# A change to a kernel

A Trainium2 kernel in raw Bass. Each change is traced through the code before it is run; then its result is given, and at the end why.

## The inputs

From the reference program:

~~~python
kernel_name = 'mk_lm_tower_d1_tok_ids512_8183c3'
~~~

The reference program's inputs, by name, type and shape:

~~~text
x: int32 [8, 1024]
L0_tok_embed_matrix: float32 [50257, 512]
L0_attn_Wq: float32 [512, 64]
L0_attn_Wk: float32 [512, 64]
L0_attn_Wv: float32 [512, 512]
L0_attn_Wf: float32 [512, 64]
L0_attn_bf: float32 [64]
L0_attn_Wo: float32 [512, 512]
L0_attn_ln_g: float32 [512]
L0_attn_ln_b: float32 [512]
L0_attn_eslots: float32 [1, 32, 512]
L0_attn_Eq: float32 [512, 512]
L0_attn_Ek: float32 [512, 512]
L0_attn_Ev: float32 [512, 512]
L0_attn_Eo: float32 [512, 512]
L0_attn_know: float32 [1, 64, 512]
L0_attn_Sin: float32 [512, 512]
L0_attn_Sg_w: float32 [512, 512]
L0_attn_Sg_b: float32 [512]
L0_attn_So: float32 [512, 512]
L0_attn_C1w: float32 [512, 128]
L0_attn_C1b: float32 [128]
L0_attn_C2w: float32 [128, 3]
L0_attn_C2b: float32 [3]
L0_ffn_gate_w: float32 [8, 512]
L0_ffn_w1: float32 [8, 512, 128]
L0_ffn_b1: float32 [8, 128]
L0_ffn_w2: float32 [8, 128, 512]
L0_ffn_b2: float32 [8, 512]
L0_ffn_sw1: float32 [512, 512]
L0_ffn_sb1: float32 [512]
L0_ffn_sw2: float32 [512, 512]
L0_ffn_sb2: float32 [512]
~~~

## The kernel

This version passes the check below. Parts that the changes do not touch are left out, as marked.

~~~python
from contextlib import ExitStack
import concourse.bass as bass
from concourse import mybir
F32 = mybir.dt.float32
F32R = mybir.dt.float32r
I32 = mybir.dt.int32
ALU = mybir.AluOpType
ACT = mybir.ActivationFunctionType
AX = mybir.AxisListType
P = 128
T = 4
GT = T * P
LN_EPS = 1e-5
DEN_EPS = 1e-6
# ... lines 15 to 20 stand in the diff
    NSEQ, _, TILES = x_idx.shape
    D = emb.shape[1]
    KB = D // P
    M = Wq.shape[1]
    SE, SS = eslots.shape[1], know.shape[1]
    HD = P
    H = D // HD
    BOT = C1w.shape[1]
    NE, _, DF = w1.shape
    GPS = TILES // T
    assert GPS == 2 and M == 64 and H * SE == P and BOT == P and DF == P and D == GT
    WES = H * SE + SS
    Q_SCALE = float(M) ** -0.5
# ... lines 34 to 37 left out
    def split3(pe, o, wh, wl, mh, ml, start, stop):
        pe.matmul(o, wh, mh, start=start, stop=False)
        pe.matmul(o, wh, ml, start=False, stop=False)
        return pe.matmul(o, wl, mh, start=False, stop=stop)
    with ExitStack() as whole:
        bank = [whole.enter_context(nc.psum_tensor(f"bank{b}", [P, GT], F32)) for b in range(8)]
        ident = whole.enter_context(nc.sbuf_tensor("ident", [P, P], F32))
        half = whole.enter_context(nc.sbuf_tensor("half", [P, T], F32))
        pass_a(nc, locals())
        pass_b(nc, locals())
def pass_a(nc, e):
    (bank, ident, half, blocks, split3) = (e[n] for n in ("bank", "ident", "half", "blocks", "split3"))
    (NSEQ, TILES, D, KB, M, SE, SS, H, GPS, WES, Q_SCALE) = (
        e[n] for n in ("NSEQ", "TILES", "D", "KB", "M", "SE", "SS", "H", "GPS", "WES", "Q_SCALE"))
    x_idx, emb, h_mid = e["x_idx"], e["emb"], e["h_mid"]
    HS = H * SE
    with nc.cleanup_on_exit(), ExitStack() as ctx:
        def sb(name, shape, dt=F32):
# ... lines 56 to 62 stand in the diff
        wwo_h, wwo_l = sb("wwo_h", [P, KB, D], F32R), sb("wwo_l", [P, KB, D], F32R)
        wve_h, wve_l = sb("wve_h", [P, D], F32R), sb("wve_l", [P, D], F32R)
        know_hl = sb("know_hl", [P, D], F32R)
# ... lines 66 to 72 stand in the diff
        ones = sb("ones", [P, 1])
        causal = sb("causal", [P, P])
        prep_a(nc, e, locals())
        h = [sb(f"h{u}", [P, T, D]) for u in range(2)]
        idx = sb("idx", [P, TILES], I32)
        xn = sb("xn", [P, T, D])
        xT_h, xT_l = sb("xT_h", [P, KB, GT], F32R), sb("xT_l", [P, KB, GT], F32R)
        ef = sb("ef", [P, GT])
        dec = sb("dec", [P, GT])
        qk = sb("qk", [P, GT])
        mix1 = sb("mix1", [P, GT])
        am = sb("am", [P, GT])
        c1s = sb("c1s", [P, GT])
        gate_b, mix_b, xf_b = [ef, dec], [qk, mix1], [am, c1s]
        lraw = sb("lraw", [P, GT])
        carry = sb("carry", [P, 2])
# ... lines 89 to 92 left out
        zc = sb("zc", [M, GT])
# ... lines 94 to 98 left out
        v_h, v_l = sb("v_h", [P, 2, D], F32R), sb("v_l", [P, 2, D], F32R)
        nT_h, nT_l = v_h, v_l
        s_h, s_l = sb("s_h", [P, D], F32R), sb("s_l", [P, D], F32R)
        n = sb("n", [P, 2, D])
        mixT_h, mixT_l = sb("mixT_h", [P, KB, GT], F32R), sb("mixT_l", [P, KB, GT], F32R)
        sx = sb("sx", [P, T, WES])
        pr = sb("pr", [P, T, 2 * P])
        mE, mS = sb("mE", [P, T, H]), sb("mS", [P, T])
        rs = sb("rs", [P, T, H + 1])
        bn6, mv, var_e = sb("bn6", [P, T, 6]), sb("mv", [P, T, 2]), sb("var_e", [P, T])
        rstd, nmr = sb("rstd", [P, T]), sb("nmr", [P, T])
        nb6, nmv, nv = sb("nb6", [P, T, 6]), sb("nmv", [P, T, 2]), sb("nv", [P, T])
        nrs, nsc, nbi = sb("nrs", [P, T]), sb("nsc", [P, T]), sb("nbi", [P, T])
# ... lines 112 to 124 stand in the diff
        BY_POOL = dict(ln_var=1, ln_rstd=1, xn_rows=T, n_rstd=T, probs=3, xf=KB)
        BY_DMA = {**{f"h_in{t}": 1 for t in range(T)}, **{f"h_stored{t}": 1 for t in range(T)}}
        per = {**BY_PE, **BY_ACT, **BY_DVE, **BY_POOL, **BY_DMA}
        sem = {name: nc.alloc_semaphore("A_" + name) for name in per}
        idx_in = nc.alloc_semaphore("A_idx_in")
# ... lines 130 to 133 left out
        def wait(eng, name, g, k=0):
            eng.wait_ge(sem[name], at(name, g, k))
        unread = nc.alloc_semaphore("A_unread")
        def waits_end(eng):
            eng.sem_inc(unread, 1)
# ... lines 139 to 146 stand in the diff
                ("ret0", "mix_mul", 0), ("ret1", "mix_mul", 1), ("gate3", "gate", 3), ("ret2", "mix_mul", 2),
                ("ret3", "mix_mul", 3), ("out0", "h_out", 0), ("nT2", "nT_lo", 2), ("out1", "h_out", 1),
                ("nT3", "nT_lo", 3)]
        USES += [(f"so{t}", "h_so", t) for t in range(T)]
        USES += [(f"xT{t}", "xT_lo", t) for t in range(T)] + [("out2", "h_out", 2), ("out3", "h_out", 3)]
# ... lines 152 to 157 stand in the diff
        def bank_free(pe, use, g):
            i = place[use] - RING
            before, signal, k = USES[i]
            slot = g - 1 if i < 0 else g
            wait(pe, signal, slot + 1 if before.startswith("xT") else slot, k)
        def flat(t):
            return t.rearrange("p a b -> p (a b)")
# ... lines 165 to 188 left out
        def _(pool):
# ... lines 190 to 199 left out
            def ln_scale(g):
                wait(pool, "ln_stats", g, T - 1)
                wait(pool, "ln_rstd", g - 1)
                waits_end(pool)
                pool.tensor_scalar(var_e[:, :], mv[:, :, 1], LN_EPS, None, ALU.add).then_inc(sem["ln_var"], 1)
# ... lines 205 to 207 left out
            def ln_rows(g, u, tiles):
                wait(pool, "ln_bias", g)
                for t in tiles:
                    wait(pool, "xT_ps", g - 1, t)
                    waits_end(pool)
                    pool.tensor_scalar(xn[:, t, :], h[u][:, t, :], rstd[:, t:t + 1], nmr[:, t:t + 1],
                                       ALU.mult, ALU.add).then_inc(sem["xn_rows"], 1)
# ... lines 215 to 218 left out
            def body(g, u, i, last):
# ... lines 220 to 225 left out
                wait(pool, "small_ps", g)
                xf(g, 0)
                xf(g, 1)
                for t in range(T):
                    wait(pool, "n_var", g, t)
                    pool.tensor_tensor(nrs[:, t:t + 1], nv[:, t:t + 1], half[:, 0:1], ALU.pow).then_inc(sem["n_rstd"], 1)
                    if t == 0:
                        wait(pool, "rE_w", g)
                        wait(pool, "es_exp", g, 1)
                        wait(pool, "aT_ps", g - 1)
                        pool.tensor_tensor(
                            pr[:, :, 0:HS].rearrange("p t (h s) -> p t h s", h=H),
                            sx[:, :, 0:HS].rearrange("p t (h s) -> p t h s", h=H),
                            rs[:, :, 0:H].unsqueeze(3).to_broadcast([P, T, H, SE]), ALU.mult).then_inc(sem["probs"], 1)
                        for z in range(2):
                            pool.tensor_tensor(
                                pr[:, :, HS + z * SS:HS + (z + 1) * SS], sx[:, :, HS:WES],
                                rs[:, :, H:H + 1].to_broadcast([P, T, SS]), ALU.mult).then_inc(sem["probs"], 1)
# ... lines 244 to 249 left out
                for c in (2, 3):
                    wait(pool, "mix", g, c - 2)
                    xf(g, c)
            def xf(g, c):
                pool.tensor_tensor(xf_b[c % 2][:, :], xT_h[:, c, :].bitcast(F32), xT_l[:, c, :].bitcast(F32),
                                   ALU.add).then_inc(sem["xf"], 1)
            loop(pool, body)
        @block.scalar
        def _(act):
            credit(act, BY_ACT)
            def xT_hi(g):
                for t in range(T):
                    wait(act, "xT_ps", g, t)
# ... lines 263 to 265 left out
                    act.activation(xT_h[:, :, t * P:(t + 1) * P], ps(f"xT{t}")[:, :].rearrange("p (k n) -> p k n", k=KB),
                                   ACT.Copy).then_inc(sem["xT_hi"], 1)
            xT_hi(0)
            def nT_hi(g, t):
# ... lines 270 to 274 left out
                act.activation(nT_h[:, t % 2, :], ps(f"nT{t}")[:, :], ACT.Copy).then_inc(sem["nT_hi"], 1)
            def v_hi(g, t):
                wait(act, "v_ps", g, t)
                if t < 2:
                    wait(act, "out_ps", g - 1, t + 2)
                else:
# ... lines 281 to 299 stand in the diff
                wait(act, "k_dec", g)
# ... lines 301 to 309 stand in the diff
                act.activation(flat(kT_hl[:, :, :]), ps("kT")[:, :], ACT.Copy).then_inc(sem["kT_sb"], 1)
# ... lines 311 to 316 stand in the diff
                for t in range(2):
                    s_hi(g, t)
                    v_hi(g, t + 2)
                    n_rows(g, t)
# ... lines 321 to 325 left out
                act.activation(sT_h[:, :], ps("sT")[:, :], ACT.Copy).then_inc(sem["sT_hi"], 1)
                nT_hi(g, 1)
                wait(act, "aT_ps", g)
                act.activation(aT_h[:, :], ps("aT")[:, :], ACT.Copy).then_inc(sem["aT_hi"], 1)
# ... lines 330 to 341 left out
            def s_hi(g, t):
                wait(act, "state_ps", g, t)
                act.activation(s_h[:, :], state[:, :], ACT.Copy).then_inc(sem["s_hi"], 1)
            def n_rows(g, t):
# ... lines 346 to 350 left out
                act.activation(n[:, t % 2, :], ps(f"num{t}")[:, :], ACT.Identity, bias=nbi[:, t:t + 1],
                               scale=nsc[:, t:t + 1]).then_inc(sem["n_rows"], 1)
            def gate_sig(g, c):
                wait(act, "gate_ps", g, c)
                if c >= 2:
                    wait(act, "mix_mul", g, c - 2)
                act.activation(gate_b[c % 2][:, :], ps(f"gate{c}")[:, :], ACT.Sigmoid,
                               bias=sgb[:, c:c + 1]).then_inc(sem["gate"], 1)
            def mix_hi(g, c):
                wait(act, "mix", g, c)
                if c == 0:
                    wait(act, "so_ps", g - 1, T - 1)
                act.activation(mixT_h[:, c, :], mix_b[c % 2][:, :], ACT.Copy).then_inc(sem["mix_hi"], 1)
            loop(act, body)
        @block.tensor
        def _(pe):
            credit(pe, BY_PE)
            def xT(g, slot):
                for t in range(T):
# ... lines 370 to 374 left out
                    last.then_inc(sem["xT_ps"], 1)
            def by_feature(g, use, signal, wh, wl):
                bank_free(pe, use, g)
                for k in range(KB):
                    last = split3(pe, ps(use)[:, :], wh(k), wl(k), xT_h[:, k, :], xT_l[:, k, :], k == 0, k == KB - 1)
                last.then_inc(sem[signal], 1)
            def v_rows(g, t):
# ... lines 382 to 385 left out
                last.then_inc(sem["v_ps"], 1)
# ... lines 387 to 392 left out
            def out_rows(g, t):
                wait(pe, "nT_lo", g, t)
                bank_free(pe, f"out{t}", g)
                o = ps(f"out{t}")[:, :]
                cols = slice(t * P, (t + 1) * P)
                split3(pe, o, aT_h[:, cols], aT_l[:, cols], wve_h[:, :], wve_l[:, :], True, False)
                for k in range(KB):
                    blk = slice(k * P, (k + 1) * P)
                    last = split3(pe, o, nT_h[:, t % 2, blk], nT_l[:, t % 2, blk], wwo_h[:, k, :], wwo_l[:, k, :],
                                  False, k == KB - 1)
                last.then_inc(sem["out_ps"], 1)
# ... lines 404 to 422 stand in the diff
                for t in range(T):
                    last = pe.transpose(ps("kT")[:, t * P:(t + 1) * P], k_hl[:, t * P:(t + 1) * P].bitcast(F32), ident[:, :])
                last.then_inc(sem["kT_ps"], 1)
                wait(pe, "q_lo", g)
                bank_free(pe, "a", g)
                for t in range(T):
                    cols = slice(t * P, (t + 1) * P)
                    pe.matmul(ps("a")[:, cols], k_hl[:, cols], q2_h[:, cols], start=True, stop=False)
                    last = pe.matmul(ps("a")[:, cols], k_hl[:, cols], q2_l[:, cols], start=False, stop=True)
# ... lines 432 to 438 stand in the diff
                                     start=True, stop=True)
                last.then_inc(sem["small_ps"], 1)
                def gate(c):
                    blk = slice(c * P, (c + 1) * P)
                    by_feature(g, f"gate{c}", "gate_ps", lambda k: wsg_h[:, k, blk], lambda k: wsg_l[:, k, blk])
                def retrieved(c):
                    blk = slice(c * P, (c + 1) * P)
                    bank_free(pe, f"ret{c}", g)
# ... lines 447 to 450 left out
                for t in range(T):
# ... lines 452 to 458 left out
                    wait(pe, "kT_sb", g)
                    wait(pe, "v_lo", g, t)
# ... lines 461 to 475 left out
                wait(pe, "probs", g, 2)
# ... lines 477 to 496 left out
                wait(pe, "mix_lo", g, KB - 1)
# ... lines 498 to 510 left out
        def _(dve):
            credit(dve, BY_DVE)
            def done(ins, name):
                ins.then_inc(sem[name], 1)
            def ln_stats(g, u, tiles):
                for t in tiles:
                    wait(dve, f"h_in{t}", g)
                    if t == 0:
                        wait(dve, "ln_var", g - 1)
                        wait(dve, "ln_bias", g - 1)
                    done(dve.bn_stats(bn6[:, t, :], h[u][:, t, :]), "ln_bn")
                for t in tiles:
                    wait(dve, "ln_bn", g, t)
                    waits_end(dve)
                    done(dve.bn_aggr(mv[:, t, :], bn6[:, t, :]), "ln_stats")
            def ln_bias(g):
                wait(dve, "ln_rstd", g)
                wait(dve, "xn_rows", g - 1, T - 1)
                done(dve.scalar_tensor_tensor(nmr[:, :], mv[:, :, 0], -1.0, rstd[:, :], ALU.mult, ALU.mult), "ln_bias")
            def xT_lo(g):
                for t in range(T):
                    wait(dve, "xT_hi", g, t)
                    cols = slice(t * P, (t + 1) * P)
                    done(dve.tensor_tensor(xT_l[:, :, cols], ps(f"xT{t}")[:, :].rearrange("p (k n) -> p k n", k=KB),
                                           xT_h[:, :, cols].bitcast(F32), ALU.subtract), "xT_lo")
            def v_lo(g, t):
                wait(dve, "v_hi", g, t)
                done(dve.tensor_tensor(v_l[:, t % 2, :], ps(f"v{t}")[:, :], v_h[:, t % 2, :].bitcast(F32),
                                       ALU.subtract), "v_lo")
            def nT_lo(g, t):
# ... lines 541 to 582 stand in the diff
                for z in range(2):
                    done(dve.scalar_tensor_tensor(q2[z * M:(z + 1) * M, :], qk[0:M, :], Q_SCALE, dec[0:M, :], ALU.mult,
                                                  ALU.mult), "q_dup")
# ... lines 586 to 592 stand in the diff
                wait(dve, "z_sum", g)
                done(dve.tensor_copy(carry[0:M, 1:2], zc[:, GT - 1:GT]), "z_carry")
                wait(dve, "k_hi", g, 1)
                done(dve.tensor_tensor(k_hl[M:2 * M, :], kf[:, :], kh[:, :].bitcast(F32), ALU.subtract), "k_lo")
                wait(dve, "q_hi", g)
                done(dve.tensor_tensor(q2_l[:, :], q2[:, :], q2_h[:, :].bitcast(F32), ALU.subtract), "q_lo")
# ... lines 599 to 606 stand in the diff
                                       causal[:, :].unsqueeze(1).to_broadcast([P, T, P]), ALU.mult), "a_mask")
                v_lo(g, 1)
                wait(dve, "a_hi", g)
                done(dve.tensor_tensor(a_l[:, :], am[:, :], a_h[:, :].bitcast(F32), ALU.subtract), "a_lo")
                wait(dve, "es_exp", g, 1)
                done(dve.tensor_reduce(rs[:, :, 0:H], sx[:, :, 0:HS].rearrange("p t (h s) -> p t h s", h=H), AX.X,
                                       ALU.add), "es_sum")
                done(dve.tensor_reduce(rs[:, :, H], sx[:, :, HS:WES], AX.X, ALU.add), "es_sum")
                wait(dve, "es_sum", g, 1)
                done(dve.reciprocal(flat(rs[:, :, :]), flat(rs[:, :, :])), "es_rec")
                wait(dve, "small_ps", g)
                small = ps("small")[:, 0:4 * T].rearrange("p (t n) -> p t n", t=T)
                done(dve.tensor_tensor(lg[:, :, :], small[:, :, 0:3], c2b[:, :].unsqueeze(1).to_broadcast([P, T, 3]),
                                       ALU.add), "lg_add")
                done(dve.tensor_scalar(den[:, :], small[:, :, 3], DEN_EPS, None, ALU.add), "den_add")
                wait(dve, "lg_add", g)
                done(dve.tensor_reduce(lm[:, :], lg[:, :, :], AX.X, ALU.max), "lg_max")
                wait(dve, "den_add", g)
# ... lines 625 to 638 left out
                wait(dve, "es_rec", g)
# ... lines 640 to 712 left out
            def mix_mul(g, c):
                wait(dve, "ret_ps", g, c)
                wait(dve, "gate", g, c)
                if c >= 2:
                    wait(dve, "mix_lo", g, c - 2)
                done(dve.tensor_tensor(mix_b[c % 2][:, :], ps(f"ret{c}")[:, :], gate_b[c % 2][:, :], ALU.mult), "mix_mul")
            def mix(g, c):
                wait(dve, "mix_mul", g, c)
                wait(dve, "xg", g, c)
                done(dve.tensor_tensor(mix_b[c % 2][:, :], mix_b[c % 2][:, :], xf_b[c % 2][:, :], ALU.subtract), "mix")
            def mix_lo(g, c):
# ... lines 724 to 745 left out
def prep_a(nc, e, r):
    bank, ident, half, blocks = e["bank"], e["ident"], e["half"], e["blocks"]
    (D, KB, M, SE, SS, H, HD, HS, WES) = (r.get(n, e.get(n)) for n in ("D", "KB", "M", "SE", "SS", "H", "HD", "HS", "WES"))
    know_hl, ones = r["know_hl"], r["ones"]
    with nc.cleanup_on_exit(), ExitStack() as ctx:
        def sb(name, shape, dt=F32):
            return ctx.enter_context(nc.sbuf_tensor(name, shape, dt))
        def new(name):
            return nc.alloc_semaphore("PA_" + name)
        raw = {n: sb("raw_" + n, [P, KB, D]) for n in ("Eq", "Sin", "Ek", "Ev", "Eo", "Wo", "Wv", "Sg_w", "So")}
        raw_qkf, raw_c1 = sb("raw_qkf", [P, KB, 4 * M]), sb("raw_c1", [P, KB, P])
        raw_es, raw_kn = sb("raw_es", [SE, D]), sb("raw_kn", [P, D])
        EqT, SinT = sb("EqT", [P, H, D]), sb("SinT", [P, KB, D])
# ... lines 759 to 765 stand in the diff
        loads = {n: new("in_" + n) for n in ("Eq", "Sin", "Ek", "Ev", "Eo", "Wo", "Wv", "Sg_w", "So", "qkf", "c1", "es",
                                             "kn", "ln", "small")}
        zeroed, ident_ok, causal_ok = new("zeroed"), new("ident_ok"), new("causal_ok")
        small_T, small_sb = new("small_T"), new("small_sb")
        big_T, big_sb = new("big_T"), new("big_sb")
        heads, heads_sb = new("heads"), new("heads_sb")
        folded, folded_sb = new("folded"), new("folded_sb")
        lnb_sb, wo_row, wo_row_sb, wo_g = new("lnb_sb"), new("wo_row"), new("wo_row_sb"), new("wo_g")
        hi, lo = new("hi"), new("lo")
        kn_split, signed = new("kn_split"), new("signed")
# ... lines 776 to 785 stand in the diff
        def _(sp):
            sp.dma_start(raw_es[:, :], e["eslots"][0]).then_inc(loads["es"], 16)
            sp.dma_start(raw_kn[0:SS, :], e["know"][0]).then_inc(loads["kn"], 16)
# ... lines 789 to 795 stand in the diff
            for n in ("Eq", "Sin", "Wo", "Sg_w"):
                act.dma_start(raw[n][:, :, :], blocks(e[n])).then_inc(loads[n], 16)
            act.dma_start(raw_c1[:, :, :], blocks(e["C1w"])).then_inc(loads["c1"], 16)
            for j in range(2 * KB):
                act.wait_ge(big_T, j + 1)
                dst = (EqT if j < KB else SinT)[:, j % KB, :]
                act.activation(dst, bank[j % 4][:, :], ACT.Copy).then_inc(big_sb, 1)
# ... lines 803 to 817 stand in the diff
            for a, v in ((ident, 0.0), (one_mat, 1.0), (half, -0.5), (ones, 1.0), (vhT, 0.0)):
                pool.memset(a[:], v).then_inc(zeroed, 1)
            pool.wait_ge(zeroed, 5)
            pool.affine_select(out=ident[:, :], in_=ident[:, :], compare_op=ALU.not_equal, fill=1.0, base=0,
                               pattern=[[-1, P]], channel_multiplier=1).then_inc(ident_ok, 1)
            pool.affine_select(out=r["causal"][:, :], in_=one_mat[:, :], compare_op=ALU.is_ge, fill=0.0, base=0,
                               pattern=[[1, P]], channel_multiplier=-1).then_inc(causal_ok, 1)
            pool.dma_start(lng[:, :], e["ln_g"].rearrange("(k p) -> p k", p=P), allow_slow_non_contiguous=True).then_inc(loads["ln"], 16)
            pool.dma_start(lnb[:, :], e["ln_b"].rearrange("(k p) -> p k", p=P), allow_slow_non_contiguous=True).then_inc(loads["ln"], 16)
            pool.dma_start(r["c1b"][:, :], e["C1b"].rearrange("(p a) -> p a", a=1), allow_slow_non_contiguous=True).then_inc(loads["small"], 16)
# ... lines 828 to 836 stand in the diff
            pe.wait_ge(loads["es"], 16)
            for k in range(KB):
                last = pe.transpose(bank[4][:, k * SE:(k + 1) * SE], raw_es[:, k * P:(k + 1) * P], ident[0:SE, 0:SE])
            last.then_inc(small_T, 1)
            pe.wait_ge(loads["kn"], 32)
            for k in range(KB):
                last = pe.transpose(bank[5][:, k * SS:(k + 1) * SS], raw_kn[0:SS, k * P:(k + 1) * P], ident[0:SS, 0:SS])
            last.then_inc(small_T, 1)
            for j in range(2 * KB):
                n, blk = ("Eq", j) if j < KB else ("Sin", j - KB)
                pe.wait_ge(loads[n], 16)
# ... lines 848 to 853 left out
            for n, o in (("Ek", bank[4]), ("Ev", bank[5])):
                pe.wait_ge(loads[n], 16)
# ... lines 856 to 861 left out
            pe.wait_ge(loads["Wo"], 16)
# ... lines 863 to 877 left out
            pe.wait_ge(loads["Eo"], 16)
# ... lines 879 to 882 left out
        def _(dve):
            dve.memset(r["sign"][0:M, :], 1.0).then_inc(signed, 1)
            dve.memset(r["sign"][M:P, :], -1.0).then_inc(signed, 1)
            dve.wait_ge(small_T, 1)
            dve.tensor_copy(esT[:, :, :].rearrange("p k n -> p (k n)"), bank[4][:, 0:KB * SE]).then_inc(small_sb, 1)
            dve.wait_ge(small_T, 2)
            dve.tensor_copy(knT[:, :, :].rearrange("p k n -> p (k n)"), bank[5][:, 0:KB * SS]).then_inc(small_sb, 1)
            dve.wait_ge(loads["ln"], 32)
            dve.tensor_copy(lnb_w[:, :, :], lnb[:, :].unsqueeze(2).to_broadcast([P, KB, P])).then_inc(lnb_sb, 1)
# ... lines 892 to 898 left out
            dve.tensor_copy(r["bias_wo"][:, :], bank[0][:, :]).then_inc(wo_row_sb, 1)
            for k in range(KB):
                dve.tensor_scalar(raw["Wo"][:, k, :], raw["Wo"][:, k, :], lng[:, k:k + 1], None, ALU.mult).then_inc(wo_g, 1)
            dve.wait_ge(loads["kn"], 32)
            dve.tensor_copy(know_hl[0:SS, :], raw_kn[0:SS, :]).then_inc(kn_split, 1)
            dve.tensor_copy(kn_hi[SS:P, :], raw_kn[SS:P, :]).then_inc(kn_split, 1)
            dve.wait_ge(kn_split, 2)
            dve.tensor_tensor(know_hl[SS:P, :], raw_kn[SS:P, :], kn_hi[SS:P, :].bitcast(F32), ALU.subtract).then_inc(kn_split, 1)
            for n, (_, _, _, full, hi_t, lo_t) in enumerate(SPLITS):
                dve.wait_ge(hi, n + 1)
# ... lines 909 to 914 stand in the diff
    h_mid, out_g = e["h_mid"], e["out_g"]
    NS = e["sw1"].shape[1] // P
    NC = NS + NE
    KC = 32
    R1 = 3 * NE
    NBUF = 4
    with nc.cleanup_on_exit(), ExitStack() as ctx:
        def sb(name, shape, dt=F32):
            return ctx.enter_context(nc.sbuf_tensor(name, shape, dt))
        up_h, dn_h = sb("up_h", [P, NC, KB, P], F32R), sb("dn_h", [P, NC, D], F32R)
        with nc.sbuf_tensor("raw_up", [P, NC, KB, P], F32) as raw_up, nc.sbuf_tensor("raw_dn", [P, NC, D], F32) as raw_dn:
# ... lines 926 to 931 left out
        before = sb("before", [P, NE, NE])
# ... lines 933 to 939 left out
        xT_h, xT_l = sb("xTb_h", [P, KB, GT], F32R), sb("xTb_l", [P, KB, GT], F32R)
# ... lines 941 to 950 left out
        BY_PE = dict(xT_ps=T, gl_ps=1, lg_ps=1, cT_ps=1, up_ps=NC, c_ps=NE, down=NC)
        BY_ACT = dict(xT_hi=T, glT=1, s_exp=1, cT_sb=1, relu=NC, hid_hi=NC)
        BY_DVE = dict(ln_bn=T, ln_stats=T, ln_bias=1, xT_lo=T, s_logit=1, s_max=1, s_sub=1, s_sum=1, s_rec=1, s_done=1, gt=1, eq=1,
# ... lines 954 to 958 left out
        sem = {name: nc.alloc_semaphore("B_" + name) for name in per}
# ... lines 960 to 962 left out
        def wait(eng, name, g, k=0):
            eng.wait_ge(sem[name], at(name, g, k))
# ... lines 965 to 971 left out
        SPLITS = [(up_in[j], raw_up[:, j], up_h[:, j], up_l[:, j]) for j in range(NC)]
        SPLITS += [(dn_in[j >= NS], raw_dn[:, j], dn_h[:, j], dn_l[:, j]) for j in range(NC)]
        POOL_SPLITS = range(NC // 2, 2 * NC, 2)
        def split_lo(eng, n, signal):
            eng.wait_ge(hi, n + 1)
            _, full, hi_t, lo_t = SPLITS[n]
            eng.tensor_tensor(lo_t, full, hi_t.bitcast(F32), ALU.subtract).then_inc(signal, 1)
# ... lines 979 to 987 left out
        USES = [("gl", "glT", 0), ("up0", "relu", 0), ("lg", "s_logit", 0), ("up1", "relu", 1), ("up2", "relu", 2),
# ... lines 989 to 994 left out
        place = {use[0]: i for i, use in enumerate(USES)}
        def ps(use):
            return bank[place[use] % RING]
        def bank_free(pe, use, g):
            i, slot = place[use] - RING, g
            if i < 0:
                slot = g - 1
                i = max(j for j in range(len(USES)) if j % RING == place[use] % RING)
            before_it, signal, k = USES[i]
            wait(pe, signal, slot + 1 if before_it.startswith("xT") else slot, k)
# ... lines 1005 to 1040 left out
        def _(pool):
# ... lines 1042 to 1063 left out
            def ln(g, u):
                wait(pool, "ln_stats", g, T - 1)
                wait(pool, "ln_rstd", g - 1)
                waits_end(pool)
                pool.tensor_scalar(var_e[:, :], mv[:, :, 1], LN_EPS, None, ALU.add).then_inc(sem["ln_var"], 1)
# ... lines 1069 to 1071 left out
                wait(pool, "ln_bias", g)
                for t in range(T):
                    if t >= 2:
                        wait(pool, "xT_ps", g, t - 2)
                    else:
                        wait(pool, "xT_ps", g - 1, t + 2)
                    waits_end(pool)
                    pool.tensor_scalar(xn[:, t % 2, :], h[u][:, t, :], rstd[:, t:t + 1], nmr[:, t:t + 1],
                                       ALU.mult, ALU.add).then_inc(sem["xn_rows"], 1)
# ... lines 1081 to 1088 left out
        def _(act):
# ... lines 1090 to 1093 left out
            def split_hi(n):
                loaded, full, hi_t, _ = SPLITS[n]
                act.wait_ge(loaded, 16)
                act.activation(hi_t, full, ACT.Copy).then_inc(hi, 1)
            def xT_hi(g):
                for t in range(T):
                    wait(act, "xT_ps", g, t)
                    if t == 0:
                        wait(act, "up_ps", g - 1, NC - 1)
                    act.activation(xT_h[:, :, t * P:(t + 1) * P], ps(f"xT{t}")[:, :].rearrange("p (k n) -> p k n", k=KB),
                                   ACT.Copy).then_inc(sem["xT_hi"], 1)
# ... lines 1105 to 1110 left out
            act.activation(b2_hi[:, :], raw_b2[:, :], ACT.Copy).then_inc(b2_split, 1)
            act.wait_ge(b_in, 32)
            def hid_hi(g, j):
# ... lines 1114 to 1121 left out
                act.activation(hid_h[:, j % NBUF, :], act_b[:, j % 2, :], ACT.Copy).then_inc(sem["hid_hi"], 1)
            def body(g, u, last):
                wait(act, "gl_ps", g)
                wait(act, "lg_ps", g - 1)
                act.activation(glT[:, :], ps("gl")[0:KC, :], ACT.Copy).then_inc(sem["glT"], 1)
                for j in range(NC):
# ... lines 1128 to 1134 left out
                    if j == 1:
                        wait(act, "s_sub", g)
                        act.activation(s[:, :, :], s[:, :, :], ACT.Exp).then_inc(sem["s_exp"], 1)
                    if j == NS - 1:
                        wait(act, "cT_ps", g)
                        wait(act, "c_ps", g - 1, NE - 1)
                        act.activation(cT[:, :], ps("cT")[0:KC, :], ACT.Copy).then_inc(sem["cT_sb"], 1)
# ... lines 1142 to 1146 left out
        def _(pe):
            credit(pe, BY_PE)
            def xT(g, slot):
                for t in range(T):
# ... lines 1151 to 1155 left out
                    last.then_inc(sem["xT_ps"], 1)
            def by_feature(g, use, signal, wh, wl):
                bank_free(pe, use, g)
                for k in range(KB):
                    last = split3(pe, ps(use)[:, :], wh(k), wl(k), xT_h[:, k, :], xT_l[:, k, :], k == 0, k == KB - 1)
                last.then_inc(sem[signal], 1)
# ... lines 1162 to 1176 left out
            def body(g, u, last_group):
                wait(pe, "xT_lo", g, T - 1)
# ... lines 1179 to 1224 left out
        def _(dve):
            credit(dve, BY_DVE)
            def done(ins, name):
                ins.then_inc(sem[name], 1)
            def ln_stats(g, u):
                for t in range(T):
                    wait(dve, f"h_in{t}", g)
                    if t == 0:
                        wait(dve, "ln_var", g - 1)
                        wait(dve, "ln_bias", g - 1)
                    done(dve.bn_stats(bn6[:, t, :], h[u][:, t, :]), "ln_bn")
                for t in range(T):
                    wait(dve, "ln_bn", g, t)
                    waits_end(dve)
                    done(dve.bn_aggr(mv[:, t, :], bn6[:, t, :]), "ln_stats")
            def ln_bias(g):
                wait(dve, "ln_rstd", g)
                wait(dve, "xn_rows", g - 1, T - 1)
                done(dve.scalar_tensor_tensor(nmr[:, :], mv[:, :, 0], -1.0, rstd[:, :], ALU.mult, ALU.mult), "ln_bias")
            def xT_lo(g):
                for t in range(T):
                    wait(dve, "xT_hi", g, t)
# ... lines 1247 to 1309 left out
            dve.tensor_tensor(gw_hl[:, :, NE:2 * NE], gate_T, gw_hl[:, :, 0:NE].bitcast(F32), ALU.subtract).then_inc(gw_sb, 1)
# ... lines 1311 to 1321 left out
            dve.tensor_scalar(hi_row[:, :], lo_row[:, :], -1.0, 1.0, ALU.mult, ALU.add).then_inc(rows_ok, 1)
            dve.wait_ge(b2_split, 1)
            dve.tensor_tensor(b2_lo[:, :], raw_b2[:, :], b2_hi[:, :].bitcast(F32), ALU.subtract).then_inc(b2_split, 1)
            dve.wait_ge(b2_split, 2)
            dve.wait_ge(rows_ok, 4)
            dve.tensor_scalar(raw_b2[:, :], b2_hi[:, :].bitcast(F32), hi_row[:, 0:1], None, ALU.mult).then_inc(b2_split, 1)
            dve.wait_ge(b2_split, 3)
            dve.scalar_tensor_tensor(b2_hl[:, :], b2_lo[:, :].bitcast(F32), lo_row[:, 0:1], raw_b2[:, :], ALU.mult,
                                     ALU.add).then_inc(b2_split, 1)
# ... lines 1331 to 1373 left out
~~~

## The check

Each version is built for the chip and then run in the instruction-level simulator with its race detector on. The run must end, and the outputs must be finite and agree with the reference within bounds. A version can fail by a data race, a semaphore race, a deadlock, NaN or inf, wrong values, a read of memory that it has not written, or a refusal by the build. The simulator fills memory that was never written with NaN and refuses most reads of bytes that still belong to an earlier tile.

## Change 1, to the kernel above

~~~diff
--- before.py
+++ after.py
@@ -15,6 +15,7 @@
 FORGET_MIN = 1e-6
 LOG_CLIP = 20.0
 F_CLIP = -30.0
+EXP_MAX = 1e38
 TOPK_EPS = 1e-20
 def lm_tower(nc, x_idx, emb, Wq, Wk, Wv, Wf, bf, Wo, ln_g, ln_b, eslots, Eq, Ek, Ev, Eo, know, Sin, Sg_w, Sg_b,
              So, C1w, C1b, C2w, C2b, gate_w, w1, b1, w2, b2, sw1, sb1, sw2, sb2, out):
@@ -56,7 +57,7 @@
             return ctx.enter_context(nc.sbuf_tensor(name, shape, dt))
         wqkf_h, wqkf_l = sb("wqkf_h", [P, KB, 4 * M], F32R), sb("wqkf_l", [P, KB, 4 * M], F32R)
         wc1_h, wc1_l = sb("wc1_h", [P, KB, P], F32R), sb("wc1_l", [P, KB, P], F32R)
-        wes_h, wes_l = sb("wes_h", [P, KB, WES], F32R), sb("wes_l", [P, KB, WES], F32R)
+        wse_h, wse_l = sb("wse_h", [P, KB, HS], F32R), sb("wse_l", [P, KB, HS], F32R)
         wv_h, wv_l = sb("wv_h", [P, KB, D], F32R), sb("wv_l", [P, KB, D], F32R)
         wsg_h, wsg_l = sb("wsg_h", [P, KB, D], F32R), sb("wsg_l", [P, KB, D], F32R)
         wso_h, wso_l = sb("wso_h", [P, KB, D], F32R), sb("wso_l", [P, KB, D], F32R)
@@ -66,7 +67,7 @@
         bias_wo = sb("bias_wo", [P, D])
         c2w = sb("c2w", [P, 3])
         c2b = sb("c2b", [P, 3])
-        c1b = sb("c1b", [P, 1])
+        c1b, c1b_neg = sb("c1b", [P, 1]), sb("c1b_neg", [P, 1])
         sgb = sb("sgb", [P, KB])
         bff = sb("bff", [P, 1])
         sign = sb("sign", [P, 1])
@@ -112,13 +113,13 @@
         lg, lm, lsum = sb("lg", [P, T, 3]), sb("lm", [P, T]), sb("lsum", [P, T])
         w = sb("w", [P, T, 3])
         den, den2, rdw = sb("den", [P, T]), sb("den2", [P, T]), sb("rdw", [P, T])
-        BY_PE = dict(xT_ps=T, c1_ps=1, f_ps=1, qk_ps=1, es_ps=2, v_ps=T, kT_ps=1, a_ps=1, small_ps=1,
+        BY_PE = dict(xT_ps=T, c1_ps=1, fs_ps=1, qk_ps=1, e_ps=1, eT_ps=1, kS_ps=1, v_ps=T, kT_ps=1, a_ps=1, small_ps=1,
                      state_ps=T, num_ps=T, nT_ps=T, aT_ps=1, sT_ps=1, ret_ps=KB, gate_ps=KB, so_ps=T, out_ps=T)
-        BY_ACT = dict(xT_hi=T, c1_sig=1, f_exp=1, qk_exp=1, ln_u=1, decay=1, es_exp=2, q_hi=1, k_hi=2,
+        BY_ACT = dict(xT_hi=T, c1_exp=1, kS_sb=1, e_sb=1, f_exp=1, qk_exp=1, ln_u=1, decay=1, es_exp=2, q_hi=1, k_hi=2,
                       v_hi=T, w_exp=1, kT_sb=1, a_hi=1, s_hi=T, n_rows=T, nT_hi=T, aT_hi=1, sT_hi=1, gate=KB,
                       mix_hi=KB)
-        BY_DVE = dict(ln_bn=T, ln_stats=T, ln_bias=1, xT_lo=T, silu=1, f_clip=1, qk_min=1, u=1, qk_elu=1, lsum_raw=1, l_clip=1, l_carry=1, q_dup=2,
-                      k_dec=1, z_sum=1, z_carry=1, qz=1, q_lo=1, k_lo=1, es_max=4, es_sub=4, es_sum=2, es_rec=1, lg_add=1,
+        BY_DVE = dict(ln_bn=T, ln_stats=T, ln_bias=1, xT_lo=T, silu_den=1, silu_rec=1, silu=1, f_clip=1, qk_min=1, u=1, qk_elu=1, lsum_raw=1, l_clip=2, l_carry=1, q_dup=2,
+                      k_dec=1, z_sum=1, z_carry=1, qz=1, q_lo=1, k_lo=1, es_max=2, es_sub=2, es_sum=2, es_rec=1, lg_add=1,
                       den_add=1, den_rec=1, den_sq=1, lg_max=1, lg_sub=1, w_sum=1, w_rec=1, w_done=1, rE_w=1, rd_w=1,
                       v_lo=T, a_mask=1, a_lo=1, s_lo=T, n_bn=T, n_stats=T, n_var=T, n_scale=T, n_bias=T, nT_lo=T, aT_lo=1,
                       sT_lo=1, xg=KB, mix_mul=KB, mix=KB, mix_lo=KB, h_bias=T, h_so=T, h_out=T)
@@ -139,8 +140,8 @@
         def credit(eng, names, step=1):
             for name in names:
                 eng.sem_inc(sem[name], per[name] * step)
-        USES = [("c1", "silu", 0), ("f", "f_clip", 0), ("qk", "qk_elu", 0), ("es0", "es_sub", 1), ("es1", "es_sub", 3),
-                ("v0", "v_lo", 0), ("v1", "v_lo", 1), ("kT", "kT_sb", 0), ("a", "a_mask", 0), ("small", "den_add", 0),
+        USES = [("fs", "f_clip", 0), ("c1", "silu", 0), ("qk", "qk_elu", 0), ("e", "e_sb", 0), ("v0", "v_lo", 0),
+                ("eT", "es_sub", 0), ("kS", "den_add", 0), ("v1", "v_lo", 1), ("kT", "kT_sb", 0), ("a", "a_mask", 0),
                 ("gate0", "gate", 0), ("num0", "n_rows", 0), ("v2", "v_lo", 2), ("num1", "n_rows", 1),
                 ("v3", "v_lo", 3), ("num2", "n_rows", 2), ("nT0", "nT_lo", 0), ("gate1", "gate", 1), ("nT1", "nT_lo", 1),
                 ("num3", "n_rows", 3), ("sT", "sT_lo", 0), ("aT", "aT_lo", 0), ("gate2", "gate", 2),
@@ -152,6 +153,7 @@
         RING = 7
         assert len(USES) % RING == 0
         place = {use[0]: i for i, use in enumerate(USES)}
+        place["small"] = place["kS"]
         state = bank[RING]
         def ps(use):
             return bank[place[use] % RING]
@@ -281,19 +283,23 @@
                     wait(act, "num_ps", g, t - 2)
                 act.activation(v_h[:, t % 2, :], ps(f"v{t}")[:, :], ACT.Copy).then_inc(sem["v_hi"], 1)
             def body(g, u, i, last):
+                wait(act, "fs_ps", g)
+                wait(act, "small_ps", g - 1)
+                act.activation(zc[:, :], ps("fs")[0:M, :], ACT.Copy).then_inc(sem["kS_sb"], 1)
+                wait(act, "f_clip", g)
+                act.activation(ef[M:P, :], ef[M:P, :], ACT.Exp, scale=-1.0).then_inc(sem["f_exp"], 1)
                 wait(act, "c1_ps", g)
-                wait(act, "mix_lo", g - 1, KB - 1)
-                act.activation(c1s[:, :], ps("c1")[:, :], ACT.Sigmoid, bias=c1b[:, 0:1]).then_inc(sem["c1_sig"], 1)
-                wait(act, "f_clip", g)
-                act.activation(ef[:, :], ef[:, :], ACT.Exp, scale=-1.0).then_inc(sem["f_exp"], 1)
+                wait(act, "mix", g - 1, KB - 1)
+                act.activation(c1s[:, :], ps("c1")[:, :], ACT.Exp, bias=c1b_neg[:, 0:1], scale=-1.0)\
+                   .then_inc(sem["c1_exp"], 1)
                 wait(act, "qk_min", g)
                 act.activation(qk[:, :], qk[:, :], ACT.Exp).then_inc(sem["qk_exp"], 1)
                 wait(act, "u", g)
-                act.activation(ef[:, :], ef[:, :], ACT.Ln).then_inc(sem["ln_u"], 1)
-                wait(act, "l_clip", g)
+                act.activation(ef[M:P, :], ef[M:P, :], ACT.Ln).then_inc(sem["ln_u"], 1)
+                wait(act, "e_ps", g)
+                act.activation(am[:, :], ps("e")[:, :], ACT.Copy).then_inc(sem["e_sb"], 1)
+                wait(act, "l_clip", g, 1)
                 act.activation(dec[:, :], dec[:, :], ACT.Exp, scale=sign[:, 0:1]).then_inc(sem["decay"], 1)
-                wait(act, "es_sub", g, 1)
-                act.activation(flat(sx[:, 0:2, :]), flat(sx[:, 0:2, :]), ACT.Exp).then_inc(sem["es_exp"], 1)
                 wait(act, "q_dup", g, 1)
                 wait(act, "ret_ps", g - 1, KB - 1)
                 act.activation(q2_h[:, :], q2[:, :], ACT.Copy).then_inc(sem["q_hi"], 1)
@@ -301,9 +307,9 @@
                 wait(act, "a_ps", g - 1)
                 act.activation(k_hl[0:M, :], kf[:, :], ACT.Copy).then_inc(sem["k_hi"], 1)
                 act.activation(kh[:, :], kf[:, :], ACT.Copy).then_inc(sem["k_hi"], 1)
-                wait(act, "es_sub", g, 3)
-                act.activation(flat(sx[:, 2:4, :]), flat(sx[:, 2:4, :]), ACT.Exp).then_inc(sem["es_exp"], 1)
                 v_hi(g, 0)
+                wait(act, "es_sub", g, 0)
+                act.activation(sx[:, :, 0:HS], sx[:, :, 0:HS], ACT.Exp).then_inc(sem["es_exp"], 1)
                 v_hi(g, 1)
                 wait(act, "kT_ps", g)
                 wait(act, "state_ps", g - 1, T - 1)
@@ -311,6 +317,8 @@
                 wait(act, "a_mask", g)
                 wait(act, "out_ps", g - 1, T - 1)
                 act.activation(a_h[:, :], am[:, :], ACT.Copy).then_inc(sem["a_hi"], 1)
+                wait(act, "es_sub", g, 1)
+                act.activation(sx[:, :, HS:WES], sx[:, :, HS:WES], ACT.Exp).then_inc(sem["es_exp"], 1)
                 wait(act, "lg_sub", g)
                 act.activation(flat(lg[:, :, :]), flat(lg[:, :, :]), ACT.Exp).then_inc(sem["w_exp"], 1)
                 gate_sig(g, 0)
@@ -404,19 +412,21 @@
             xT(0, -1)
             def body(g, u, i, last_group):
                 wait(pe, "xT_lo", g, T - 1)
+                by_feature(g, "fs", "fs_ps", lambda k: wqkf_h[:, k, 2 * M:], lambda k: wqkf_l[:, k, 2 * M:])
                 by_feature(g, "c1", "c1_ps", lambda k: wc1_h[:, k, :], lambda k: wc1_l[:, k, :])
-                by_feature(g, "f", "f_ps", lambda k: wqkf_h[:, k, 2 * M:], lambda k: wqkf_l[:, k, 2 * M:])
                 by_feature(g, "qk", "qk_ps", lambda k: wqkf_h[:, k, 0:2 * M], lambda k: wqkf_l[:, k, 0:2 * M])
-                for b in range(2):
-                    bank_free(pe, f"es{b}", g)
-                    for j in range(2):
-                        t = 2 * b + j
-                        for k in range(KB):
-                            last = split3(pe, ps(f"es{b}")[:, j * WES:(j + 1) * WES], xT_h[:, k, t * P:(t + 1) * P],
-                                          xT_l[:, k, t * P:(t + 1) * P], wes_h[:, k, :], wes_l[:, k, :],
-                                          k == 0, k == KB - 1)
-                    last.then_inc(sem["es_ps"], 1)
+                by_feature(g, "e", "e_ps", lambda k: wse_h[:, k, :], lambda k: wse_l[:, k, :])
                 v_rows(g, 0)
+                wait(pe, "e_sb", g)
+                bank_free(pe, "eT", g)
+                for t in range(T):
+                    last = pe.transpose(ps("eT")[:, t * P:(t + 1) * P], am[:, t * P:(t + 1) * P], ident[:, :])
+                last.then_inc(sem["eT_ps"], 1)
+                wait(pe, "kS_sb", g)
+                bank_free(pe, "kS", g)
+                for t in range(T):
+                    last = pe.transpose(ps("kS")[:, t * SS:(t + 1) * SS], zc[:, t * P:(t + 1) * P], ident[0:SS, 0:SS])
+                last.then_inc(sem["kS_ps"], 1)
                 v_rows(g, 1)
                 wait(pe, "k_lo", g)
                 bank_free(pe, "kT", g)
@@ -432,7 +442,7 @@
                 last.then_inc(sem["a_ps"], 1)
                 wait(pe, "silu", g)
                 wait(pe, "qz", g)
-                bank_free(pe, "small", g)
+                wait(pe, "es_sub", g, 1)
                 for t in range(T):
                     pe.matmul(ps("small")[:, 4 * t:4 * t + 3], c1s[:, t * P:(t + 1) * P], c2w[:, :], start=True, stop=True)
                     last = pe.matmul(ps("small")[:, 4 * t + 3:4 * t + 4], zc[:, t * P:(t + 1) * P], ones[0:M, :],
@@ -541,42 +551,45 @@
                 wait(dve, "nT_hi", g, t)
                 done(dve.tensor_tensor(nT_l[:, t % 2, :], ps(f"nT{t}")[:, :], nT_h[:, t % 2, :].bitcast(F32),
                                        ALU.subtract), "nT_lo")
-            def es(g, b):
-                two = slice(2 * b, 2 * b + 2)
-                e2 = ps(f"es{b}")[:, 0:2 * WES].rearrange("p (t n) -> p t n", t=2)
-                eE = e2[:, :, 0:HS].rearrange("p t (h s) -> p t h s", h=H)
-                wait(dve, "es_ps", g, b)
-                done(dve.tensor_reduce(mE[:, two, :], eE, AX.X, ALU.max), "es_max")
-                done(dve.tensor_reduce(mS[:, two], e2[:, :, HS:WES], AX.X, ALU.max), "es_max")
-                if b == 0:
-                    wait(dve, "probs", g - 1, 2)
-                wait(dve, "es_max", g, 2 * b)
-                done(dve.tensor_tensor(sx[:, two, 0:HS].rearrange("p t (h s) -> p t h s", h=H), eE,
-                                       mE[:, two, :].unsqueeze(3).to_broadcast([P, 2, H, SE]), ALU.subtract), "es_sub")
-                wait(dve, "es_max", g, 2 * b + 1)
-                done(dve.tensor_tensor(sx[:, two, HS:WES], e2[:, :, HS:WES],
-                                       mS[:, two].unsqueeze(2).to_broadcast([P, 2, SS]), ALU.subtract), "es_sub")
+            def slot_scores(g):
+                eE = ps("eT")[:, :].rearrange("p (t h s) -> p t h s", t=T, h=H)
+                wait(dve, "eT_ps", g)
+                wait(dve, "probs", g - 1, 2)
+                done(dve.tensor_reduce(mE[:, :, :], eE, AX.X, ALU.max), "es_max")
+                wait(dve, "es_max", g, 0)
+                done(dve.tensor_tensor(sx[:, :, 0:HS].rearrange("p t (h s) -> p t h s", h=H), eE,
+                                       mE[:, :, :].unsqueeze(3).to_broadcast([P, T, H, SE]), ALU.subtract), "es_sub")
+            def know_scores(g):
+                e2 = ps("kS")[:, 0:T * SS].rearrange("p (t n) -> p t n", t=T)
+                wait(dve, "kS_ps", g)
+                done(dve.tensor_reduce(mS[:, :], e2, AX.X, ALU.max), "es_max")
+                wait(dve, "es_max", g, 1)
+                done(dve.tensor_tensor(sx[:, :, HS:WES], e2, mS[:, :].unsqueeze(2).to_broadcast([P, T, SS]),
+                                       ALU.subtract), "es_sub")
             def body(g, u, i, last):
-                wait(dve, "c1_sig", g)
-                done(dve.scalar_tensor_tensor(c1s[:, :], ps("c1")[:, :], c1b[:, 0:1], c1s[:, :], ALU.add, ALU.mult), "silu")
-                wait(dve, "f_ps", g)
-                wait(dve, "mix_mul", g - 1, KB - 1)
-                done(dve.tensor_scalar(ef[:, :], ps("f")[:, :], bff[:, 0:1], F_CLIP, ALU.add, ALU.max), "f_clip")
+                wait(dve, "fs_ps", g)
+                wait(dve, "mix", g - 1, KB - 1)
+                done(dve.tensor_scalar(ef[M:P, :], ps("fs")[M:P, :], bff[M:P, 0:1], F_CLIP, ALU.add, ALU.max), "f_clip")
+                wait(dve, "f_exp", g)
+                done(dve.tensor_scalar(ef[M:P, :], ef[M:P, :], 1.0, 1.0 / FORGET_MIN, ALU.add, ALU.min), "u")
                 wait(dve, "qk_ps", g)
                 wait(dve, "mix_lo", g - 1, KB - 1)
                 done(dve.tensor_scalar(qk[:, :], ps("qk")[:, :], 0.0, None, ALU.min), "qk_min")
-                wait(dve, "f_exp", g)
-                done(dve.tensor_scalar(ef[:, :], ef[:, :], 1.0, 1.0 / FORGET_MIN, ALU.add, ALU.min), "u")
+                wait(dve, "c1_exp", g)
+                done(dve.tensor_scalar(c1s[:, :], c1s[:, :], 1.0, EXP_MAX, ALU.add, ALU.min), "silu_den")
+                wait(dve, "ln_u", g)
+                wait(dve, "l_carry", g - 1)
+                done(dve.tensor_tensor_scan(lraw[M:P, :], ones[M:P, :].to_broadcast([M, GT]), ef[M:P, :],
+                                            carry[M:P, 0:1] if u else 0.0, ALU.mult, ALU.subtract), "lsum_raw")
+                wait(dve, "lsum_raw", g)
+                for z in range(2):
+                    done(dve.tensor_scalar(dec[z * M:(z + 1) * M, :], lraw[M:P, :], -LOG_CLIP, LOG_CLIP, ALU.max, ALU.min),
+                         "l_clip")
+                done(dve.tensor_copy(carry[M:P, 0:1], lraw[M:P, GT - 1:GT]), "l_carry")
                 wait(dve, "qk_exp", g)
                 done(dve.scalar_tensor_tensor(qk[:, :], ps("qk")[:, :], 0.0, qk[:, :], ALU.max, ALU.add), "qk_elu")
-                wait(dve, "ln_u", g)
-                wait(dve, "l_carry", g - 1)
-                done(dve.tensor_tensor_scan(lraw[:, :], ones[:, :].to_broadcast([P, GT]), ef[:, :],
-                                            carry[:, 0:1] if u else 0.0, ALU.mult, ALU.subtract), "lsum_raw")
-                wait(dve, "lsum_raw", g)
-                done(dve.tensor_scalar(dec[:, :], lraw[:, :], -LOG_CLIP, LOG_CLIP, ALU.max, ALU.min), "l_clip")
-                done(dve.tensor_copy(carry[:, 0:1], lraw[:, GT - 1:GT]), "l_carry")
-                es(g, 0)
+                wait(dve, "silu_den", g)
+                done(dve.reciprocal(c1s[:, :], c1s[:, :]), "silu_rec")
                 wait(dve, "decay", g)
                 wait(dve, "qk_elu", g)
                 wait(dve, "q_lo", g - 1)
@@ -586,7 +599,7 @@
                 wait(dve, "k_lo", g - 1)
                 done(dve.tensor_tensor(kf[:, :], qk[M:2 * M, :], dec[M:2 * M, :], ALU.mult), "k_dec")
                 wait(dve, "k_dec", g)
-                wait(dve, "small_ps", g - 1)
+                wait(dve, "kS_ps", g)
                 wait(dve, "z_carry", g - 1)
                 done(dve.tensor_tensor_scan(zc[:, :], ones[0:M, :].to_broadcast([M, GT]), kf[:, :],
                                             carry[0:M, 1:2] if u else 0.0, ALU.mult, ALU.add), "z_sum")
@@ -599,8 +612,11 @@
                 wait(dve, "z_carry", g)
                 wait(dve, "q_dup", g, 0)
                 done(dve.tensor_tensor(zc[:, :], zc[:, :], q2[0:M, :], ALU.mult), "qz")
-                es(g, 1)
+                wait(dve, "silu_rec", g)
+                done(dve.scalar_tensor_tensor(c1s[:, :], ps("c1")[:, :], c1b[:, 0:1], c1s[:, :], ALU.add, ALU.mult), "silu")
                 v_lo(g, 0)
+                know_scores(g)
+                slot_scores(g)
                 wait(dve, "a_ps", g)
                 done(dve.tensor_tensor(am[:, :].rearrange("p (t n) -> p t n", t=T),
                                        ps("a")[:, :].rearrange("p (t n) -> p t n", t=T),
@@ -759,7 +775,7 @@
         esT, knT = sb("esT", [P, KB, SE]), sb("knT", [P, KB, SS])
         khT = sb("khT", [P, H, SE])
         vhT = sb("vhT", [P, H, HS])
-        wes, wve = sb("wes", [P, KB, WES]), sb("wve", [P, D])
+        wse, wve = sb("wse", [P, KB, HS]), sb("wve", [P, D])
         kn_hi = sb("kn_hi", [P, D], F32R)
         lng, lnb, lnb_w = sb("lng", [P, KB]), sb("lnb", [P, KB]), sb("lnb_w", [P, KB, P])
         one_mat = sb("one_mat", [P, P])
@@ -776,10 +792,10 @@
         SPLITS = [("Wv", loads["Wv"], 16, raw["Wv"], r["wv_h"], r["wv_l"]),
                   ("Sg_w", loads["Sg_w"], 16, raw["Sg_w"], r["wsg_h"], r["wsg_l"]),
                   ("So", loads["So"], 16, raw["So"], r["wso_h"], r["wso_l"]),
-                  ("qkf", loads["qkf"], 64, raw_qkf, r["wqkf_h"], r["wqkf_l"]),
+                  ("qkf", loads["qkf"], 48, raw_qkf, r["wqkf_h"], r["wqkf_l"]),
                   ("c1", loads["c1"], 16, raw_c1, r["wc1_h"], r["wc1_l"]),
                   ("Wo", wo_g, KB, raw["Wo"], r["wwo_h"], r["wwo_l"]),
-                  ("wes", folded_sb, 2, wes, r["wes_h"], r["wes_l"]),
+                  ("wse", folded_sb, 1, wse, r["wse_h"], r["wse_l"]),
                   ("wve", folded_sb, 3, wve, r["wve_h"], r["wve_l"])]
         block = ctx.enter_context(nc.Block())
         @block.sync
@@ -789,7 +805,7 @@
             sp.dma_start(raw_kn[SS:2 * SS, :], e["know"][0]).then_inc(loads["kn"], 16)
             for n in ("Ek", "Ev", "Eo", "Wv", "So"):
                 sp.dma_start(raw[n][:, :, :], blocks(e[n])).then_inc(loads[n], 16)
-            for j, n in enumerate(("Wq", "Wk", "Wf", "Wf")):
+            for j, n in ((0, "Wq"), (1, "Wk"), (3, "Wf")):
                 sp.dma_start(raw_qkf[:, :, j * M:(j + 1) * M], blocks(e[n])).then_inc(loads["qkf"], 16)
         @block.scalar
         def _(act):
@@ -803,15 +819,17 @@
             act.wait_ge(heads, 1)
             act.activation(khT[:, :, :].rearrange("p h s -> p (h s)"), bank[4][:, 0:HS], ACT.Copy).then_inc(heads_sb, 1)
             act.wait_ge(folded, 1)
-            act.activation(wes[:, :, 0:HS], bank[5][:, 0:KB * HS].rearrange("p (k n) -> p k n", k=KB), ACT.Copy,
+            act.activation(wse[:, :, :], bank[5][:, 0:KB * HS].rearrange("p (k n) -> p k n", k=KB), ACT.Copy,
                            scale=float(HD) ** -0.5).then_inc(folded_sb, 1)
             act.wait_ge(folded, 2)
-            act.activation(wes[:, :, HS:WES], bank[6][:, 0:KB * SS].rearrange("p (k n) -> p k n", k=KB), ACT.Copy,
+            act.activation(raw_qkf[:, :, 2 * M:3 * M], bank[6][:, 0:KB * SS].rearrange("p (k n) -> p k n", k=KB), ACT.Copy,
                            scale=float(D) ** -0.5).then_inc(folded_sb, 1)
             act.wait_ge(folded, 3)
             act.activation(wve[:, :], bank[7][:, :], ACT.Copy).then_inc(folded_sb, 1)
             for _, ready, value, full, hi_t, _ in SPLITS:
                 act.wait_ge(ready, value)
+                if full is raw_qkf:
+                    act.wait_ge(folded_sb, 2)
                 act.activation(hi_t[:], full[:], ACT.Copy).then_inc(hi, 1)
         @block.gpsimd
         def _(pool):
@@ -828,9 +846,7 @@
             pool.dma_start(r["sgb"][:, :], e["Sg_b"].rearrange("(k p) -> p k", p=P), allow_slow_non_contiguous=True).then_inc(loads["small"], 16)
             pool.dma_start(r["c2w"][:, :], e["C2w"]).then_inc(loads["small"], 16)
             pool.dma_start(r["c2b"][:, :], e["C2b"].rearrange("(a n) -> a n", a=1).to_broadcast([P, 3])).then_inc(loads["small"], 16)
-            for z in range(2):
-                pool.dma_start(r["bff"][z * M:(z + 1) * M, :], e["bf"].rearrange("(p a) -> p a", a=1), allow_slow_non_contiguous=True).then_inc(loads["small"], 16)
-            pool.wait_ge(loads["small"], 96)
+            pool.dma_start(r["bff"][M:P, :], e["bf"].rearrange("(p a) -> p a", a=1), allow_slow_non_contiguous=True).then_inc(loads["small"], 16)
         @block.tensor
         def _(pe):
             pe.wait_ge(ident_ok, 1)
@@ -909,6 +925,9 @@
                 dve.tensor_tensor(lo_t[:], full[:], hi_t[:].bitcast(F32), ALU.subtract).then_inc(lo, 1)
             dve.wait_ge(lo, len(SPLITS))
             dve.wait_ge(signed, 2)
+            dve.wait_ge(loads["small"], 80)
+            dve.tensor_scalar(r["c1b_neg"][:, :], r["c1b"][:, :], -1.0, None, ALU.mult).then_inc(signed, 1)
+            dve.wait_ge(signed, 3)
 def pass_b(nc, e):
     (bank, ident, half, blocks, split3) = (e[n] for n in ("bank", "ident", "half", "blocks", "split3"))
     NSEQ, D, KB, NE, GPS = (e[n] for n in ("NSEQ", "D", "KB", "NE", "GPS"))
~~~

### Trace

1. Hunks in diff order:
- `EXP_MAX` is a new constant.
- `wes_h/l` [P,KB,WES] become `wse_h/l` [P,KB,HS]; `c1b_neg` is new.
- The semaphore tables change: `fs_ps`, `e_ps`, `eT_ps`, `kS_ps`, `c1_exp`, `kS_sb`, `e_sb`, `silu_den` and `silu_rec` are new, `l_clip` is 2, and `es_max` and `es_sub` fall from 4 to 2.
- `USES` begins fs, c1, qk, e, v0, eT, kS, v1, kT, a. `place["small"] = place["kS"]`.
- The ACT body copies `fs` into `zc`, runs exp for the silu, copies `e` into `am`, and splits the es exp by columns.
- The PE body has `fs`, c1, qk, `e`, then transposes into `eT` and `kS`; `small` waits for `es_sub` 1.
- The DVE gets `slot_scores` and `know_scores`, a half-width forget path, reciprocal for silu, and `z_sum` waiting `kS_ps`.
- The prep changes: `wse`, `qkf` count 48 with the know fold put in columns 2M:3M, `bff` on M:P only, `small` load count 80, `c1b_neg` computed.

2. Ring. The first seven uses sit in banks fs 0, c1 1, qk 2, e 3, v0 4, eT 5, kS 6; then v1 0, kT 1, a 2. The printed list has 23 entries to gate2, 9 more to nT3, 4 so, 4 xT and 2 out: 42, so `len(USES) % RING == 0` holds. fs follows so3, c1 follows xT0, eT follows out2, kS follows out3.

3. Does v1 overwrite bank 0 while ACT still reads `ps("fs")[0:M, :]`? The release named is `f_clip`, a DVE signal. PE waits `kS_sb` before the kS transposes, and these precede `v_rows(g, 1)`, so the ACT read is finished too. ACT reads partitions 0-63 and DVE 64-127 of bank 0 at once; the Trainium skill's PSUM page states that collisions are by bank and 32-partition quadrant, and the quadrants differ. Closed.

4. `zc` as staging. ACT writes it after `small_ps` g-1, which follows `qz` g-1 and so the carry read. PE reads it for kS, and DVE `z_sum` waits `kS_ps` g before overwriting. Closed.

5. `am` as staging for `e`. The ACT queue has already met `wait(act, "mix", g - 1, KB - 1)`, which covers its use as `xf_b[0]`; `a_lo` of g-1 lies earlier on that same DVE path. The transposes signal `eT_ps`, and `a_mask` comes after `slot_scores`, which waits it. Order holds.

6. Prep. The small loads are c1b, sgb, c2w, c2b and bff: 5 x 16 = 80, equal to the wait. qkf has three loads: 48, and `act.wait_ge(folded_sb, 2)` orders the fold copy before the hi split. The DVE lo split waits `hi`. `signed` reaches 3 with the `c1b_neg` increment. wse needs `folded_sb` 1. Each byte of raw_qkf is written: Wq, Wk, fold, Wf. No fault.

7. New partition shifts. `dec[z*M:(z+1)*M]` is written from `lraw[M:P]`: one tensor input, so the two-input quadrant condition does not arise. The scan takes `ones[M:P]` and `ef[M:P]`, both starting at 64. The exp denominator is capped at 1e38 before the reciprocal. Fine.

8. Can DVE reach silu in group 0? Of other engines' signals it waits `fs_ps`, then `f_exp`, `qk_ps`, `c1_exp`, `ln_u`, `qk_exp`, `decay`, `kS_ps`, `k_hi`, `q_hi`. ACT issues zc copy, f_exp, c1_exp, qk_exp, ln_u, e_sb, decay in that order. DVE produces f_clip, u, qk_min, then `silu_den`, then the scan and two `l_clip`; each ACT wait is met by an earlier DVE line. PE issues e before v_rows, then eT after `e_sb`, kS after `kS_sb`, giving `kS_ps` for `z_sum`. `kT` waits silu through c1's entry, and silu needs only PE work up to kS. The chain runs to `v_lo(g, 0)`.

9. Then come `know_scores(g)` and after it `slot_scores(g)`. Do the indices agree with this order? `es_max` has 2 increments per group. Each comes from one `tensor_reduce`, one in either function. `slot_scores` uses `wait(dve, "es_max", g, 0)`, `know_scores` uses `wait(dve, "es_max", g, 1)`. The index convention shows in the old code: both reduces were issued, then 2b was waited for the first and 2b+1 for the second; so index 0 means the first increment of the group and 1 the second.

10. Hand run in group 0, counting above the credited base. `know_scores`: `kS_ps` is met, the reduce into `mS` raises es_max to 1. The next DVE line waits for index 1, that is count 2. The only other increment is the reduce in `slot_scores`, which stands later on the same DVE queue. The skill's PSUM page gives the VectorE queue as strict FIFO, so that reduce cannot pass the wait. No other engine increments `es_max`; the credit is a fixed base of one group. DVE stops.

11. Could the credit hide it? `credit` adds `per[name] * step`, which satisfies the g-1 waits such as `wait(dve, "probs", g - 1, 2)`; `at` itself is left out, but a g=0 wait satisfied by credit would leave every wait of this kind meaningless in the passing version. The count stays short by one.

12. What hangs behind it: PE waits `es_sub` 1 for small, ACT waits `es_sub` 0 and later `a_mask`, Pool waits `a_lo` and later `small_ps`. All depend on DVE.

13. The same inversion would also mislabel `es_sub`: index 0 would be the know subtraction while ACT exponentiates columns 0:HS, and `slot_scores` would read mE after a wait met by the other reduce. Those accesses lie beyond the blocked wait, so a race there is not reached.

14. Ranking: the `es_max` wait in `know_scores` is certain on every schedule and comes in the first group; the `es_sub` mislabelling is behind it. The places of steps 3 to 8 are ordered by printed waits. The forecast is a stop with DVE waiting for its own later reduce.

Verdict before the run: it deadlocks (chance of passing: 3 in 100).

### Result

The version deadlocked.

~~~text
DeadlockException: Deadlock detected!
simulate(): machine quiescent with 42 timeline(s) still parked — deadlock:
  core 0 I-1522: parked on SemWait { wait: SyncWait { sync_type: semaphore, id: 164, ant_name: Some("A_es_sub"), wait_mode: sem_ge_reg, wait_value: None, wait_reg: Some("PE_tmp_1519") }, receive_overhead_ns: 29 }
  core 0 I-3341: parked on SemWait { wait: SyncWait { sync_type: semaphore, id: 163, ant_name: Some("A_es_max"), wait_mode: sem_ge_reg, wait_value: None, wait_reg: Some("DVE_tmp_3319") }, receive_overhead_ns: 7 }
  core 0 I-382: parked on SemWait { wait: SyncWait { sync_type: semaphore, id: 195, ant_name: Some("A_h_so"), wait_mode: sem_ge_reg, wait_value: None, wait_reg: Some("SP_tmp_379") }, receive_overhead_ns: 0 }
[cut]
~~~

## Trying a fix

Step 10 found it: DVE's parked `A_es_max` wait (I-3341) is that wait, and PE's `A_es_sub` (I-1522) hangs behind it as step 12 says. Calling `slot_scores` first restores both indices; renumbering `es_max` alone would leave step 13's `es_sub` mislabelling. The message is cut.

~~~diff
--- before.py
+++ after.py
@@ -616,6 +616,6 @@
                 done(dve.scalar_tensor_tensor(c1s[:, :], ps("c1")[:, :], c1b[:, 0:1], c1s[:, :], ALU.add, ALU.mult), "silu")
                 v_lo(g, 0)
+                slot_scores(g)
                 know_scores(g)
-                slot_scores(g)
                 wait(dve, "a_ps", g)
                 done(dve.tensor_tensor(am[:, :].rearrange("p (t n) -> p t n", t=T),
~~~

Slot scores now supply count 1 of `es_max` and `es_sub`, knowledge scores count 2, as ACT, PE and `USES` expect. `eT_ps` needs only `e_sb` and the previous group's release, so no new cycle appears, and the `probs` wait now precedes both writes to `sx`. No semaphore total changes. The remaining risk is a second fault hidden by the first-group stop, perhaps in left-out lines; the printed orders look sound. Chance of passing: 87 in 100.

The patched version passed the check.

The run confirms that calling `slot_scores(g)` first ends the deadlock and that no second fault shows in the simulator; the patched version was not run on a chip. This cures the fault. Only the order of two calls changes, and no wait is added. PE issues `eT` before `kS`, and `z_sum` already waits `kS_ps`, so both sets of transposes are finished before either call. The forecast's "`eT_ps` needs only `e_sb`" and a release is false: `v_rows(g, 0)` also precedes the transposes on PE.

## Why change 1 failed

The rule that decides the case comes from the code: a queue must not wait for an increment that it issues later itself. Before the change, `es` issued both reduces ahead of either `es_max` wait, so both counts were already on their way. The Trainium skill's PSUM page calls VectorE's queue strict FIFO, so a chip would hang too (not run).

The trace in hindsight. Steps 9 and 10 decided it, and they hold. Steps 9 and 11 rest on the left-out `at` and on the meaning of the index; the deadlock and the passing run settle that the credit did not hide the missing increment. The second fault of step 13, `es_sub` labels naming the wrong subtraction, was never reached in the failing run. The patched version does not have it: index 0 is again the subtraction into columns 0:HS and index 1 the one into HS:WES. The passing run also bears out the orders of steps 3 to 8, under the simulator only.

To carry over. When one semaphore counts increments from several helper functions, check the index in every wait, on every engine, against the order in which the body calls those helpers.
